# A change to a kernel

A Trainium2 kernel in Tile. Each change is traced through the code before it is run; then its result is given, and at the end why.

## The inputs

From the reference program:

~~~python
kernel_name = 'mk_macaron_d1_jaxref_r4_a65c74'
~~~

The reference program's inputs, by name, type and shape:

~~~text
L0_attn_x: float32 [8, 1024, 256]
L0_attn_gamma_h: float32 [256]
L0_attn_wq_h: float32 [256, 512]
L0_attn_wkv_h: float32 [256, 1024]
L0_attn_wo_h: float32 [512, 256]
L0_attn_ln_g: float32 [256]
L0_attn_ln_b: float32 [256]
L0_attn_wqkv_l: float32 [256, 1536]
L0_attn_wo_l: float32 [512, 256]
L0_attn_rt_q: float32 [256]
L0_attn_rt_kv: float32 [256]
L0_ffn_router_w: float32 [256, 8]
L0_ffn_router_b: float32 [8]
L0_ffn_W1: float32 [8, 256, 128]
L0_ffn_b1: float32 [8, 128]
L0_ffn_W2: float32 [8, 128, 256]
L0_ffn_b2: float32 [8, 256]
~~~

## The kernel

This version passes the check below. Parts that the changes do not touch are left out, as marked.

~~~python
import math
from bisect import insort
from contextlib import ExitStack
import concourse.bacc as bacc
import concourse.bass as bass
import concourse.tile as tile
from concourse import mybir
from concourse.bass import ts
from concourse.masks import make_identity
from concourse._compat import with_exitstack
from concourse.tensor_handle import Tile
F32 = mybir.dt.float32
BF16 = mybir.dt.bfloat16
F16 = mybir.dt.float16
I32 = mybir.dt.int32
AF = mybir.ActivationFunctionType
ALU = mybir.AluOpType
AX = mybir.AxisListType
PSUM = bass.MemoryType.PSUM
DRAM = bass.MemoryType.DRAM
SP = mybir.EngineType.SP
SYNC = mybir.DependencyInfo(mybir.DependencyClass.Sync, mybir.DependencyReason.DATA)
TABLES = (AF.Exp, AF.Gelu)
P = 128
B, N, D = 8, 1024, 256
NT = N // P
KD = D // P
E, FE = 8, 128
H, DH, W = 8, 64, 64
INNER = H * DH
KI = INNER // P
NSEL = 256
HALF = 512
EPS = 1e-5
MASKED = -(2.0**100)
FIRST = ((1,), (2, 3), (4, 5), (6, 7))
LAST = ((0, 1), (2, 3), (4,), (5,), (6,))
EARLY = (7,)
MOST = max(map(len, FIRST + LAST))
def slots(many):
    return (many * 2 * N + E * (P - 1)) // P
WROW = KD * FE + D + 1
PE, DVE, ACT, POOL, DMA = "tensor", "vector", "scalar", "gpsimd", "sync"
ENGINES = (PE, DVE, ACT, POOL, DMA)
LATE, LATE_DMA = 150, 500
SIGNAL = {PE: 45, DVE: 26, ACT: 24, POOL: 24, DMA: 17}
SWITCH = 1295
AHEAD = 40
ROUNDS, MORE = 5, 1.15
RATE = 270.0
TURN = 185
QUARTER = 29
GATE = 3413.0
def span(a):
# ... lines 55 to 62 left out
    row = math.prod(t.shape[1:])
# ... lines 64 to 67 left out
    return (t.name, p, p + steps[0][1], lo, hi)
def free(a):
    return math.prod(a.shape[1:])
class Op:
    def __init__(self, plan, engines, call, outs, ins, kind, **how):
        self.engines, self.call, self.kind, self.how = engines, call, kind, how
        self.outs, self.ins = outs, ins
        self.k, self.group, self.waits, self.made = len(plan.ops), None, (), None
        self.behind = None
        plan.ops.append(self)
    def cost(self, engine):
        kind, how = self.kind, self.how
# ... lines 80 to 103 left out
class Engine:
    def __init__(self, plan, name):
        self.plan, self.name = plan, name
# ... lines 107 to 141 left out
    @staticmethod
    def work(method, out, ins, kw):
        rows, cols, n = ins[0].shape[0], free(ins[0]), free(out)
        if method == "transpose":
# ... lines 146 to 148 left out
        array = (64 if rows <= 64 else 128, 64 if cols <= 64 else 128)
# ... lines 150 to 155 left out
class Plan:
    def __init__(self, tc, draft=None):
        self.tc, self.nc, self.ops = tc, tc.nc, []
        self.tag = {}
        self.draft = draft
        self.banks = 0
        self.loose = []
        for name in ENGINES:
            setattr(self, name, Engine(self, name))
    def pool(self, ctx, name, bufs, **where):
        made = ctx.enter_context(self.tc.tile_pool(name=name, bufs=1, **where))
        shared, count = name not in ("cons", "dram"), {}
        class Pool:
            @staticmethod
            def tile(shape, dtype, tag, name):
                if shared:
                    count[tag] = count.get(tag, -1) + 1
                    tag = f"{tag}.{count[tag] % bufs}"
                t = made.tile(shape, dtype, tag=tag, name=name)
                if shared:
                    self.tag[t.name] = tag
                return t
        return Pool
    def banked(self, ctx, name, bufs, **where):
        made = ctx.enter_context(self.tc.tile_pool(name=name, bufs=1, **where))
        self.banks, ready = bufs, {}
        def make(shape, dtype, tile_name, i):
            return made.tile(shape, dtype, tag=f"{name}.{i}", name=tile_name)
# ... lines 184 to 189 left out
            def tile(shape, dtype, name):
                i = len(self.loose)
                self.loose.append((shape, dtype, name))
                if self.draft:
                    assert self.draft.loose[i] == self.loose[i]
                    return ready[i]
                t = make(shape, dtype, name, 0)
                self.tag[t.name] = i
                return t
        return Pool
    def copy(self, dst, src):
        nc = self.nc
        def call(engine):
            return nc.vector.tensor_copy(dst, src) if engine == DVE else nc.scalar.copy(dst, src)
        return Op(self, (DVE, ACT), call, [dst], [src], "copy")
    def scale(self, dst, by):
        nc = self.nc
        def call(engine):
            return getattr(nc, engine).tensor_tensor(dst, dst, by, op=ALU.mult)
        return Op(self, (DVE, POOL), call, [dst], [dst, by], "mult")
    def count(self, dst, src):
        nc = self.nc
        def call(_):
            with nc.allow_low_precision(reason="whole numbers up to 8"):
                return nc.vector.tensor_reduce(dst, src, axis=AX.X, op=ALU.add)
        return Op(self, (DVE,), call, [dst], [src], "tensor_reduce")
    def numbers(self, index):
        nc, values = self.nc, []
        def call(_):
            made, got = nc.values_load_multi_w_load_instructions(
                index,
                engines=[SP],
                min_val=0,
                max_val=E - 1,
                skip_runtime_bounds_check_because="the experts' numbers are bounded on the chip",
            )
            values.extend(got)
            return made[0]
# ... lines 228 to 232 left out
        def call(_):
            return nc.sync.dma_start(
                out=dst,
                in_=table[bass.ds(values[i], 1), :, :].rearrange("e p c -> (e p) c"),
            )
# ... lines 238 to 252 left out
        seen, tiles = {}, {}
        before = [set() for _ in ops]
# ... lines 255 to 306 left out
    def turned(before):
        after = [[] for _ in before]
        for k, qs in enumerate(before):
            for q in qs:
                after[q].append(k)
        return after
    def in_turn(self, before, result, bank_of):
        place = {k: i for i, (_, k, _) in enumerate(result)}
        before = [set(qs) for qs in before]
        lines = {}
        for i in sorted(range(len(bank_of)), key=lambda i: min(place[k] for k in self.users[i])):
            lines.setdefault(bank_of[i], []).append(i)
        for line in lines.values():
            for i, j in zip(line, line[1:]):
                for k in self.users[j]:
                    before[k].update(self.users[i])
        return before
    def schedule(self, before, after, rank):
        ops = self.ops
        missing = [len(qs) for qs in before]
        ready = [0.0] * len(ops)
        waiting = {e: [] for e in ENGINES}
        for o in ops:
            if not missing[o.k]:
                for e in o.engines:
                    insort(waiting[e], (rank[o.k], o.k))
        now = dict.fromkeys(ENGINES, 0.0)
        table, array, lane, end = None, (128, 128), 0.0, 0.0
# ... lines 335 to 338 left out
        free_at = dict.fromkeys(range(self.banks), 0.0)
        def run(t, work):
            while work > 1e-6:
                while clock[1] + GATE <= t:
                    busy = clock[2] / GATE
                    clock[0] = 1.0 if busy > (0.93 if clock[0] < 1 else 0.52) else 0.5
                    clock[1] += GATE
                    clock[2] = 0.0
                step = min(work / clock[0], clock[1] + GATE - t)
                clock[2] += step
                t += step
                work -= step * clock[0]
            return t
        def next_of(e):
            best, looked = None, 0
            for r, k in waiting[e]:
                how = ops[k].how
                t = max(now[e], ready[k] + SIGNAL[e])
# ... lines 357 to 376 left out
        while len(result) < len(ops):
# ... lines 378 to 380 left out
            for x in o.engines:
                waiting[x].remove((rank[k], k))
            stale = set(o.engines)
            func = o.how.get("func")
# ... lines 385 to 418 left out
            for q in after[k]:
# ... lines 420 to 422 left out
                if not missing[q]:
                    for x in ops[q].engines:
                        insort(waiting[x], (rank[q], q))
                        stale.add(x)
            for x in stale:
                found[x] = next_of(x)
        return end, result, length, bank_of
    def backward(self, before, result, length, bank_of):
        n = len(self.ops)
        before = self.in_turn(before, result, bank_of)
        after = self.turned(before)
        begin, engine = [0.0] * n, [None] * n
# ... lines 435 to 438 left out
        ready, from_end = [0.0] * n, [0.0] * n
        waiting = {e: [] for e in ENGINES}
        for k in range(n):
            if not missing[k]:
                insort(waiting[engine[k]], (-begin[k], -k))
        now = dict.fromkeys(ENGINES, 0.0)
        def next_of(e):
            best = None
            for b, k in waiting[e][:AHEAD]:
                t = max(now[e], ready[-k] - takes[-k])
                place = (t if t > now[e] + 60 else now[e], b, k)
                if best is None or place < best[0]:
                    best = (place, t, -k)
            return best and best[1:]
        found = {e: next_of(e) for e in ENGINES}
        for _ in range(n):
            e = min((e for e in ENGINES if found[e]), key=lambda e: found[e][0])
            t, k = found[e]
            waiting[e].remove((-begin[k], -k))
            now[e] = from_end[k] = t + takes[k]
            stale = {e}
            for q in before[k]:
# ... lines 461 to 466 left out
                if not missing[q]:
                    insort(waiting[x], (-begin[q], -q))
                    stale.add(x)
            for x in stale:
                found[x] = next_of(x)
        return from_end
    def order(self):
        before = self.edges()
        after = self.turned(before)
        this = best = self.schedule(before, after, range(len(self.ops)))
        for _ in range(ROUNDS):
            from_end = self.backward(before, *this[1:])
            this = self.schedule(before, after, [-t for t in from_end])
            best = min(best, this, key=lambda x: x[0])
        self.best = best
        self.opened = list(best[3].items())
        return [(k, e) for _, k, e in best[1]]
    def emit(self, order):
        tc = self.tc
        with tc.manual_schedule():
            for k, e in order:
# ... lines 488 to 490 left out
                for q in o.waits:
                    tc.add_manual_dep(o.made, q.made.name, SYNC, reason="what was sent is there")
# ... lines 493 to 496 left out
def macaron(tc: tile.TileContext, *args):
    with tile.TileContext(bacc.Bacc("TRN2", target_bir_lowering=False, num_devices=1)) as scratch:
        draft = Plan(scratch)
        program(draft, *args)
        order = draft.order()
    plan = Plan(tc, draft)
    program(plan, *args, order=order)
# ... lines 504 to 525 left out
):
    cons = nc.pool(ctx, "cons", 1)
    one = nc.pool(ctx, "one", 1)
    two = nc.pool(ctx, "two", 2)
    three = nc.pool(ctx, "three", 3)
    wpool = nc.pool(ctx, "wpool", 6)
    psim = nc.pool(ctx, "psim", 2, space=PSUM)
# ... lines 533 to 536 left out
    h_a = [dram.tile([N, D], F32, tag=f"h_a{b}", name=f"h_a{b}") for b in range(B)]
    h_b = [dram.tile([N, D], F32, tag=f"h_b{b}", name=f"h_b{b}") for b in range(B)]
    wpk = dram.tile([E, P, WROW], F32, tag="wpk", name="wpk")
    def by_tile(src, b):
        return src[b].rearrange("(t p) d -> p t d", p=P)
    def load(src, name):
        t = cons.tile(list(src.shape), F32, tag=name, name=name)
        nc.scalar.dma_start(out=t, in_=src)
        return t
    x1_0 = one.tile([P, NT, D], F32, tag="x1", name="x1_0at")
    first_loads = []
    def in_line(out, in_, **kw):
        o = nc.sync.dma_start(out=out, in_=in_, **kw)
        o.behind = first_loads[-1] if first_loads else None
        first_loads.append(o)
    def load_x1_0(t):
        in_line(x1_0[:, t : t + 2, :], by_tile(x, 0)[:, t : t + 2, :])
# ... lines 554 to 557 left out
    def all_experts(name, dma_start, between=None):
        t = one.tile([P, 2 * E * D], F32, tag="hbuf", name=name)
# ... lines 560 to 571 left out
    rw_sb = cons.tile([P, KD, 4 * E], F32, tag="rw_sb", name="rw_sb")
    nc.vector.memset(rw_sb, 0.0)
    nc.scalar.dma_start(out=rw_sb[:, :, :E], in_=router_w)
    rb_sb = cons.tile([P, E], F32, tag="rb_sb", name="rb_sb")
# ... lines 576 to 581 left out
    ident = cons.tile([P, P], F32, tag="ident", name="ident")
    make_identity(nc, ident)
    mhalf = cons.tile([P, NT], F32, tag="mhalf", name="mhalf")
    nc.gpsimd.memset(mhalf, -0.5)
    econst = cons.tile([P, 1], F32, tag="econst", name="econst")
    nc.gpsimd.memset(econst, math.e)
    lower = cons.tile([P, E, E], BF16, tag="lower", name="lower")
# ... lines 589 to 598 left out
    later = cons.tile([P, P], BF16, tag="later", name="later")
# ... lines 600 to 609 left out
    ones = cons.tile([P, 1], F32, tag="ones", name="ones")
    nc.gpsimd.memset(ones, 1.0)
    ones_b = cons.tile([P, P], BF16, tag="ones_b", name="ones_b")
    nc.gpsimd.memset(ones_b, 1.0)
    first = cons.tile([P, slots(MOST)], F32, tag="first", name="first")
# ... lines 615 to 621 left out
    place_f = two.tile([P, D], F32, tag="o", name="place_f")[:, :P]
# ... lines 623 to 629 left out
    place = cons.tile([P, P], F16, tag="place", name="place")
    nc.vector.tensor_copy(place, place_f)
    by_row = cons.tile([P, NT], F32, tag="by_row", name="by_row")
    by_part = cons.tile([P, MOST * NT], F32, tag="by_part", name="by_part")
    for t, tiles, parts, base in [(by_row, P, 1, 0)] + [
        (by_part[:, ts(i, NT)], 1, NT, i * N) for i in range(MOST)
    ]:
# ... lines 637 to 643 left out
    b2_sb = two.tile([P, D], F32, tag="o", name="b2_sb")[:96, :]
    nc.vector.memset(b2_sb, 0.0)
    expert = cons.tile([96, 1], F32, tag="expert", name="expert")
# ... lines 647 to 656 left out
    all_sel = cons.tile([96, E], BF16, tag="all_sel", name="all_sel")
    nc.vector.tensor_scalar(all_sel, place_f[:96, :E], expert, None, op0=ALU.is_equal)
    b2_part = two.tile([P, 2 * D], BF16, tag="hrow", name="b2_part")[:96, :D]
    b2_s = cons.tile([96, D], BF16, tag="b2_s", name="b2_s")
# ... lines 661 to 666 left out
    def load_later(src, name):
        t = cons.tile([P, *src.shape[-2:]] if name == "rt_sb" else list(src.shape), F32, tag=name, name=name)
        attention_weights.append((t, src.partition_broadcast(P) if name == "rt_sb" else src))
        return t
    lng_sb = load_later(ln_g, "lng_sb")
    lnb_sb = load_later(ln_b, "lnb_sb")
    wqkv_sb = load_later(wqkv_l, "wqkv_sb")
# ... lines 674 to 678 left out
    gam16 = cons.tile([P, KD], F32, tag="gam16", name="gam16")
    nc.vector.tensor_scalar_mul(gam16, gam_sb, D**0.5)
    evict = nc.copy
    def bank(name):
        return pmm.tile([P, HALF], F32, name=name)
    def stats(src, n):
        st = two.tile([P, NT, 6], F32, tag="st", name=f"st_{n}")
        mv = two.tile([P, NT, 2], F32, tag="mv", name=f"mv_{n}")
        ve = two.tile([P, NT], F32, tag="ve", name=f"ve_{n}")
        rstd = two.tile([P, NT], F32, tag="rstd", name=f"rstd_{n}")
# ... lines 689 to 696 left out
        return mv, rstd
    def normalise(dst, src, mv, rstd, t):
        nc.vector.tensor_scalar(
            dst, src, mv[:, t, 0:1], rstd[:, t : t + 1], op0=ALU.subtract, op1=ALU.mult
        )
    v = one.tile([P, NT, INNER], F32, tag="v", name="v")
    kT = one.tile([P, KI, N], F32, tag="kT", name="kT")
    qT = one.tile([P, KI, N], F32, tag="qT", name="qT")
    light_done, written = [0], {}
    last_tiles, ended = [], [0]
    def sized(pool, shape, dtype, tag, name, most):
        t = pool.tile([shape[0], most], dtype, tag=tag, name=name)
        t = t[:, : math.prod(shape[1:])]
        return t if len(shape) == 2 else t.rearrange("p (a b) -> p a b", a=shape[1])
    def split(at, n):
        shape = list(at.shape)
        low = sized(one, shape, F32, "low", f"low_{n}", 2 * MOST * NT)
        high = sized(one, shape, F32, "high", f"high_{n}", 2 * MOST * NT)
        whole = sized(two, shape, I32, "cmp", f"whole_{n}", 512)
        nc.vector.tensor_copy(whole, at)
        nc.vector.tensor_single_scalar(whole, whole, -P, op=ALU.bitwise_and)
        nc.vector.tensor_copy(high, whole)
        nc.vector.tensor_tensor(low, at, high, op=ALU.subtract)
        return high, low
    def who(dst, high, low, tiles, numbers, starts, stops, n):
# ... lines 722 to 731 left out
        spot = two.tile([P, NT, P], F16, tag="cmp", name=f"spot_{n}")
# ... lines 733 to 744 left out
    def rows(f, src, group, routed):
        many, g = len(group), f"{group[0]}f{f}"
        NS, T = slots(many), many * NT
        ys = passing.tile([MOST * N, D], F32, tag=f"y{f}", name=f"y_{g}")[: many * N, :]
        def small(shape, name, dtype=F32, pool=one):
            most = math.prod(shape[1:]) * MOST // many if T in shape else shape[1]
            return sized(pool, shape, dtype, name, f"{name}_{g}", most)
        lg = small([P, T, E], "lg")
        rank = small([P, T, E], "erank", BF16)
        for i_b, b in enumerate(group):
            n = f"{b}f{f}"
            y = one.tile([P, NT, D], F32, tag="rows", name=f"rows_{n}")
# ... lines 757 to 761 left out
            for hf in range(2):
                yT = one.tile([P, KD, HALF], F32, tag="yTf", name=f"yTf_{n}_{hf}")
# ... lines 764 to 797 left out
        nc.vector.tensor_reduce(tot, cnt, axis=AX.X, op=ALU.add)
# ... lines 799 to 804 left out
        nc.vector.tensor_tensor_scan(end, ones.to_broadcast([P, E]), pad, 0.0, op0=ALU.mult, op1=ALU.add)
# ... lines 806 to 822 left out
        at, best = small([P, 2, T], f"at_{f}", I32, (two, three)[f]), []
        for c in range(2):
            both = two.tile([P, 2, T, E], F32, tag="cmp", name=f"mine_{g}_{c}")
# ... lines 826 to 858 left out
        cmp = two.tile([P, NS, E], F32, tag="cmp", name=f"ends_{g}")
# ... lines 860 to 866 left out
        nc.vector.tensor_reduce(te, cmp, axis=AX.X, op=ALU.add)
# ... lines 868 to 876 left out
    def experts(f, group, routed, results):
        many, n = len(group), f"{group[0]}f{f}"
        NS = slots(many)
        _, _, te_i, sel, rows_of, token = routed[group[0]]
        ys = passing.tile([slots(MOST) * P, D], F32, tag=f"ys{f}", name=f"ys_{n}")[: NS * P, :]
        for q in range(0, NS, 4):
# ... lines 883 to 885 left out
            ph = pexp.tile([P, 4, P], F32, tag="ph", name=f"ph_{n}_{q}")
            for j in range(0, here, 2):
                m = f"{n}_{q}_{j}"
                two_of = min(2, here - j)
                xp = three.tile([P, 2, D], F32, tag="xp", name=f"xp_{m}")
                for i in range(two_of):
# ... lines 892 to 900 left out
                    w = wpool.tile([P, WROW], F32, tag="wt", name=f"wt_{m}_{i}")
# ... lines 902 to 907 left out
                xT = two.tile([P, 2, KD, P], F32, tag="xTe", name=f"xTe_{m}")
# ... lines 909 to 920 left out
            act = two.tile([P, 4, P], F32, tag="act", name=f"act_{n}_{q}")
            for i in range(here):
                nc.scalar.activation(act[:, i, :], ph[:, i, :], AF.Gelu, bias=wt[i][:, WROW - 1 : WROW])
            for j in range(0, here, 2):
# ... lines 925 to 944 left out
                yp = two.tile([P, 2, D], F32, tag="yp", name=f"yp_{m}")
# ... lines 946 to 953 left out
    def better(ls, rank, tiles, n):
        mine = ls.unsqueeze(3).to_broadcast([P, tiles, E, E])
        other = ls.unsqueeze(2).to_broadcast([P, tiles, E, E])
        gt = two.tile([P, tiles, E, E], F32, tag="cmp", name=f"gt_{n}")
        eq = two.tile([P, tiles, E, E], F32, tag="cmp", name=f"eq_{n}")
        nc.vector.tensor_tensor(gt, other, mine, op=ALU.is_gt)
        nc.vector.tensor_tensor(eq, other, mine, op=ALU.is_equal)
        nc.vector.tensor_tensor(
            eq, eq, lower.unsqueeze(1).to_broadcast([P, tiles, E, E]), op=ALU.mult
        )
        nc.vector.tensor_tensor(gt, gt, eq, op=ALU.add)
        nc.count(rank, gt)
# ... lines 966 to 976 left out
        some = 4 * E * tiles
# ... lines 978 to 986 left out
    def softmax(best, name_of):
        e = name_of("gexp")
        nc.vector.tensor_tensor(e, best[1], best[0], op=ALU.subtract)
        ex = name_of("gex")
        nc.gpsimd.tensor_tensor(ex, econst.to_broadcast([P, e.shape[1]]), e, op=ALU.pow)
        gate = name_of("gate0"), name_of("gate1")
        nc.vector.tensor_scalar(e, ex, 1.0, 2.0, op0=ALU.add, op1=ALU.mult)
        nc.vector.reciprocal(gate[0], e)
        nc.vector.tensor_tensor(gate[1], gate[0], ex, op=ALU.mult)
        return gate
    def dense(rows_of, weights, n, yT=None):
        m = len(rows_of)
        w1_of, w2_of = weights
        st = two.tile([P, NT, 6], F32, tag="st", name=f"st_{n}")
        mv = two.tile([P, NT, 2], F32, tag="mv", name=f"mv_{n}")
        ve = two.tile([P, NT], F32, tag="ve", name=f"ve_{n}")
        rstd = two.tile([P, NT], F32, tag="rstd", name=f"rstd_{n}")
# ... lines 1004 to 1008 left out
        if yT is None:
            yT = one.tile([P, KD, HALF], F32, tag="yTf", name=f"yTf_{n}")
        for h in range(m // 2):
            pt = bank(f"pt_{n}_{h}")
            for i in range(2):
                y = two.tile([P, D], F32, tag="y", name=f"y_{n}_{h}_{i}")
# ... lines 1015 to 1020 left out
        logits(lg, yT, two.tile([P, D], F32, tag="y", name=f"turned_{n}"), m, n)
# ... lines 1022 to 1024 left out
        both = two.tile([P, 3, m, E], F32, tag="cmp", name=f"mine_{n}")
# ... lines 1026 to 1039 left out
        for e in range(E):
            ph = pexp.tile([P, 4, P], F32, tag="ph", name=f"ph_{n}_{e}")
# ... lines 1042 to 1050 left out
            act = two.tile([P, 4, P], F32, tag="act", name=f"act_{n}_{e}")
# ... lines 1052 to 1081 left out
    def combine(dst, routed, results, t, n):
        (at, gate), (ys, size) = routed[:2], results
        for c in range(2):
            col = slice(t, t + 1)
            got = three.tile([P, D], F32, tag="got", name=f"got{c}_{n}_{t}")
# ... lines 1087 to 1096 left out
    def last(b, routed, results):
        for t in range(NT):
            o = two.tile([P, D], F32, tag="o", name=f"o_{b}_{t}")
            nc.sync.dma_start(out=o, in_=by_tile(h_b, b)[:, t, :]).waits = completed[b]
            combine(o, routed[b], results[b], t, f"{b}o")
            nc.sync.dma_start(out=by_tile(out, b)[:, t, :], in_=o)
            yield
    def soften(sim, keys, n):
        nmax = three.tile([P, 4], F32, tag="nmax", name=f"nmax_{n}")
        nc.vector.tensor_reduce(
            nmax.rearrange("p (c j) -> p c j", c=2),
            sim.rearrange("p j c k -> p c j k"),
            axis=AX.X,
            op=ALU.max,
            negate=True,
        )
        pool, tag = (one, "ah") if keys > 3 * W else (two, "a")
        a = pool.tile([P, 4, keys], F32, tag=tag, name=f"a_{n}")
        asum = three.tile([P, 4], F32, tag="asum", name=f"asum_{n}")
        for c in range(2):
            for j in range(2):
                i = 2 * c + j
                nc.scalar.activation(
                    a[:, i, :],
                    sim[:, j, c, :],
                    AF.Exp,
                    bias=nmax[:, i : i + 1],
                    accum_out=asum[:, i : i + 1],
                )
        nc.vector.reciprocal(asum, asum)
        nc.scale(a, asum.unsqueeze(2).to_broadcast([P, 4, keys]))
        return a
    def keys_first(a, starts, n):
        pa = bank(f"pa_{n}")
        for i in range(4):
            k = slice(starts[i % 2], starts[i % 2] + P)
            nc.tensor.transpose(pa[:, ts(i, P)], a[:, i, k], ident)
        at = three.tile([P, 4, P], F32, tag="at", name=f"at_{n}")
        evict(at.rearrange("p i q -> p (i q)"), pa)
        return at
    def attend_heavy(qT, q0, kT, v, n, loT):
        for g in range(2):
            sim = psim.tile([P, 2, HALF], F32, tag="sim", name=f"sim_{n}_{g}")
            sim = sim.rearrange("p j (c k) -> p j c k", c=2)
            for c in range(2):
                for j in range(2):
                    r = slice(j * DH, (j + 1) * DH)
                    nc.tensor.matmul(
                        sim[:, j, c, :],
                        qT[r, 2 * g + c, q0 : q0 + P],
                        kT[r, 2 * g + c, :],
                        start=True,
                        stop=True,
                    )
            a = soften(sim, 2 * P, f"{n}_{g}")
            at = [keys_first(a, (kc * P, kc * P), f"{n}_{g}_{kc}") for kc in range(2)]
            pav = bank(f"pav_{n}_{g}")
            for c in range(2):
                for kc in range(2):
                    for j in range(2):
                        hh = (4 * g + 2 * c + j) * DH
                        nc.tensor.matmul(
                            pav[j * DH : (j + 1) * DH, ts(c, P)],
                            v(kc)[:, hh : hh + DH],
                            at[kc][:, 2 * c + j, :],
                            start=(kc == 0),
                            stop=(kc == 1),
                        )
            evict(loT[:, ts(g, 2), :].rearrange("p c q -> p (c q)"), pav[:, : 2 * P])
            yield
    OWN, OTHER = (0, W), (P, 0)
    def windows_beside(t):
        return [w for w in range(2) if (w == 0 and t > 0) or (w == 1 and t + 1 < NT)]
    def scores_light(t, g, n):
        q0 = t * P
        sim = psim.tile([P, 2, HALF], F32, tag="sim", name=f"sim_{n}_{g}")
        sim = sim[:, :, : 6 * W].rearrange("p j (c k) -> p j c k", c=2)
        def score(c, w, j, at, k0, keys):
            some, r = slice(w * W, (w + 1) * W), slice(j * DH, (j + 1) * DH)
            nc.tensor.matmul(
                sim[some, j, c, at : at + keys],
                qT[r, 2 * g + c, q0 + w * W : q0 + (w + 1) * W],
                kT[r, 2 * g + c, k0 : k0 + keys],
                start=True,
                stop=True,
            ).how["work"] = QUARTER * keys / W
        beside = windows_beside(t)
        for w in range(2):
            if w not in beside:
                some = slice(w * W, (w + 1) * W)
                for j in range(2):
                    nc.vector.memset(sim[some, j, :, OTHER[j] : OTHER[j] + W], MASKED)
        for c in range(2):
            apart = []
            for w in range(2):
                for j in range(2):
                    if w in beside and w != j:
                        score(c, w, j, 0, q0 - W * j, 3 * W)
                        continue
                    score(c, w, j, OWN[j], q0, P)
                    if w in beside:
                        apart.append((c, w, j, OTHER[j], q0 - W if w == 0 else q0 + P, W))
            for one_of in apart:
                score(*one_of)
        return soften(sim, 3 * W, f"{n}_{g}")
    def values_light(a, vside, t, g, loT, n):
        at = keys_first(a, OWN, f"{n}_{g}_0")
        pb = bank(f"pb_{n}_{g}")
        for c in range(2):
            pair = a[:, 2 * c : 2 * c + 2, :].rearrange("p j k -> p (j k)")
            nc.tensor.transpose(pb[:, ts(c, P)], pair[:, P : 2 * P], ident)
        bt = two.tile([P, 2, P], F32, tag="bt", name=f"bt_{n}_{g}")
        evict(bt.rearrange("p c q -> p (c q)"), pb[:, : 2 * P])
        pav = bank(f"pav_{n}_{g}")
        beside = windows_beside(t)
        for c in range(2):
            for j in range(2):
                hh = (4 * g + 2 * c + j) * DH
                nc.tensor.matmul(
                    pav[j * DH : (j + 1) * DH, ts(c, P)],
                    v[:, t, hh : hh + DH],
                    at[:, 2 * c + j, :],
                    start=(c == 0),
                    stop=False,
                )
        for c in range(2):
            for w in beside:
                for j in range(2):
                    r = slice(j * DH, (j + 1) * DH)
                    hh = (4 * g + 2 * c + j) * DH
                    q = c * P + w * W
                    if w == j:
                        vs = vside[r, 2 * g + c, :]
                    else:
                        vs = v[r, t + 2 * w - 1, hh : hh + DH]
                    nc.tensor.matmul(
                        pav[r, q : q + W],
                        vs,
                        bt[r, c, w * W : (w + 1) * W],
                        start=False,
                        stop=(c == 1 and w == beside[-1]),
                    )
        evict(loT[:, ts(g, 2), :].rearrange("p c q -> p (c q)"), pav[:, : 2 * P])
    def pc_of(pr, i):
        return pr[:, ts(i, 4 * NT)]
    def front(b, routed, results, xTs, chosen):
        n = f"{b}at"
        x1 = x1_0
        if b:
            x1 = one.tile([P, NT, D], F32, tag="x1", name=f"x1_{n}")
            nc.sync.dma_start(out=x1, in_=by_tile(x, b))
        for t in range(NT):
            if b:
# ... lines 1250 to 1257 left out
        rstd2 = two.tile([P, NT], F32, tag="rstd2", name=f"rstd2_{n}")
# ... lines 1259 to 1263 left out
        xT = one.tile([P, KD, N], F32, tag="xT", name=f"xT_{n}")
        for hf in range(2):
            for h in (2 * hf, 2 * hf + 1):
                pt = bank(f"pt_{n}_{h}")
                for i in range(2):
                    t = 2 * h + i
                    y = two.tile([P, D], F32, tag="y", name=f"y_{n}_{t}")
# ... lines 1271 to 1284 left out
        sc = two.tile([P, 2, NT], F32, tag="sc", name=f"sc_{n}")
        for t in range(NT):
            for r in range(2):
                junk = two.tile([P, D], F32, tag="y", name=f"junk_{n}_{t}_{r}")
# ... lines 1289 to 1299 left out
        work = one.tile([P, 3, 32], F32, tag="work", name=f"work_{n}")
# ... lines 1301 to 1324 left out
        for i in range(8):
            if i == 4:
                nc.vector.tensor_tensor(left, left, behind, op=ALU.add)
            over = two.tile([P, 1024], BF16, tag="cmp", name=f"over_{n}_{i}")[:, : 30 * NT]
# ... lines 1329 to 1335 left out
            many = one.tile([P, 30], BF16, tag="many", name=f"many_{n}_{i}")
# ... lines 1337 to 1357 left out
        taken = one.tile([P, 2, 2, NT], BF16, tag="taken", name=f"taken_{n}")
# ... lines 1359 to 1398 left out
        token = two.tile([P, 2, 2], I32, tag="best", name=f"best_i_{n}")
# ... lines 1400 to 1405 left out
    def heavy(b, chosen, spread):
        n = f"{b}at"
        token = chosen[b]
        hbuf = one.tile([P, 4096], F32, tag="hbuf", name=f"hbuf_{n}")
# ... lines 1410 to 1426 left out
        mv = one.tile([P, 4, 2], F32, tag="hmv", name=f"hmv_{n}")
        st = one.tile([P, 4, 6], F32, tag="hst", name=f"hst_{n}")
# ... lines 1429 to 1431 left out
        rn = two.tile([P, 4], F32, tag="rn", name=f"rn_{n}")
# ... lines 1433 to 1487 left out
        for qt in range(2):
# ... lines 1489 to 1503 left out
            else:
                hrow = two.tile([P, D], F32, tag="hrow", name=f"hrow_{n}_{qt}")
# ... lines 1506 to 1511 left out
    def project(b, xTs, hf):
        n = f"{b}at"
        xT = xTs[b]
        assert light_done[0] >= (16 * b if hf else 16 * b - 6)
        for t in range(4 * hf, 4 * hf + 4):
            pv = bank(f"lv_{n}_{t}")
            for k in range(KD):
                nc.tensor.matmul(
                    pv,
                    xT[:, k, ts(t, P)],
                    wqkv_sb[:, k, 2 * INNER :],
                    start=(k == 0),
                    stop=(k == KD - 1),
                )
            evict(v[:, t, :], pv)
            yield
        for c in range(KI):
            pk = bank(f"lk_{n}_{c}_{hf}")
            for k in range(KD):
                nc.tensor.matmul(
                    pk,
                    wqkv_sb[:, k, INNER + c * P : INNER + (c + 1) * P],
                    xT[:, k, ts(hf, HALF)],
                    start=(k == 0),
# ... lines 1536 to 1548 left out
            nc.scalar.mul(qT[:, c, ts(hf, HALF)], pq, DH**-0.5)
            if c == KI - 1:
                written[hf] = b
                if hf == 1:
                    del xTs[b]
            yield
    def light(b):
        n = f"{b}at"
        has, sides = {}, {}
        last_rows_of = []
        if b == B - 1:
            t = one.tile([P, NT, D], F32, tag="x1", name="x1_last")
# ... lines 1561 to 1563 left out
        def prepare(t):
            ha = three.tile([P, D], F32, tag="ha", name=f"ha_{n}_{t}")
            nc.sync.dma_start(out=ha, in_=by_tile(h_a, b)[:, t, :]).waits = completed.get(b, ())
            vside = two.tile([P, KI, DH], F32, tag="vside", name=f"vside_{n}_{t}")
            for w, src in enumerate((t - 1, t + 1)):
                if 0 <= src < NT:
                    nc.sync.dma_start(
                        out=vside[w * W : (w + 1) * W, :, :],
                        in_=v[(1 - w) * W : (2 - w) * W, src, :].rearrange(
                            "p (c j d) -> p c j d", c=KI, j=2
                        )[:, :, w, :],
                    )
            has[t], sides[t] = ha, vside
        def finish(t, loT):
            po = bank(f"lo_{n}_{t}")
            for c in range(KI):
                nc.tensor.matmul(
                    po[:, :D],
                    loT[:, c, :],
                    wol_sb[:, c, :],
                    start=(c == 0),
                    stop=(c == KI - 1),
                )
            ha = has.pop(t)
            if last_rows_of:
                nc.vector.tensor_tensor(last_rows_of[t], po[:, :D], ha, op=ALU.add)
                ended[0] = t + 1
                return
            nc.vector.tensor_tensor(ha, po[:, :D], ha, op=ALU.add)
            nc.sync.dma_start(out=by_tile(h_b, b)[:, t, :], in_=ha)
        prepare(0)
        waiting = None
        for t in range(NT):
            loT = two.tile([P, KI, P], F32, tag="loT", name=f"loT_{n}_l{t}")
            for g in range(2):
                assert written[0] == b and (t < 3 or written[1] == b)
                a = scores_light(t, g, f"{n}l{t}")
                if waiting is not None:
                    values_light(*waiting)
                    light_done[0] += 1
                    if g == 0:
                        finish(t - 1, waiting[4])
                if g == 0 and t + 1 < NT:
                    prepare(t + 1)
                waiting = (a, sides[t], t, g, loT, f"{n}l{t}")
                yield
        values_light(*waiting)
        light_done[0] += 1
        finish(NT - 1, waiting[4])
# ... lines 1613 to 1615 left out
    def add_heavy(b, h):
        n = f"{b}at"
        sent = []
        for qt in range(2):
            o = nc.gpsimd.indirect_dma_start(
                h,
                bass.IndirectOffsetOnAxis(ap=chosen[b][:, 0, qt : qt + 1], axis=0),
                spread[b][qt],
                None,
                bounds_check=N - 1,
                compute_op=ALU.add,
            )
            o.group = f"sent_{n}"
            sent.append(o)
        completed[b] = sent
    def first_dense():
        tiles = [x1_0[:, t, :] for t in range(NT)]
        for hf in range(2):
            yT = qT[:, :KD, ts(hf, HALF)]
            yield from dense(tiles[4 * hf : 4 * hf + 4], experts_0, f"0f0_{hf}", yT)
    def last_dense(c, last_weights):
        if not last_weights:
            last_weights.extend(all_experts("experts_1", nc.sync.dma_start))
        assert ended[0] >= 2 * c + 2
        yield from dense(last_tiles[2 * c : 2 * c + 2], last_weights, f"7f1_{c}")
        for t in (2 * c, 2 * c + 1):
            nc.sync.dma_start(out=by_tile(out, B - 1)[:, t, :], in_=last_tiles[t])
        yield
    routed, results = ({}, {}), ({}, {})
    xTs, chosen, spread, completed = {}, {}, {}, {}
    def first_rows(group):
        return rows(0, x, group, routed[0])
    def first_experts(group):
        yield from experts(0, group, routed[0], results[0])
    def front_of(b):
        if b < B:
            yield from front(b, routed[0], results[0], xTs, chosen)
    def heavy_of(b):
        if b < B:
            yield from heavy(b, chosen, spread)
    def project_of(b, hf):
        if b < B:
            yield from project(b, xTs, hf)
    def last_rows(group):
        return rows(1, h_b, group, routed[1])
    def last_experts(group):
        yield from experts(1, group, routed[1], results[1])
    def last_sum(b):
        if b >= 0:
            yield from last(b, routed[1], results[1])
    def attention_loads():
        for t, src in attention_weights:
            in_line(t, src)
        yield
    def steps(group):
        return 5 * len(group) + 4, -(-slots(len(group)) // 4)
    sides = []
    for group in FIRST:
        a, z = steps(group)
        at = group[0] - 2
# ... lines 1676 to 1691 left out
        at = b - 0.28 if b in EARLY else b
# ... lines 1693 to 1700 left out
        at = B - 1 + (4 * c + 5) / 17
# ... lines 1702 to 1706 left out
    for _, _, stage in sorted(order_of, key=lambda o: o[:2]):
        next(stage, None)
    assert all(next(stage, None) is None for stage, _, _, _ in sides)
    if order:
        nc.emit(order)
def kernel(**inputs):
# ... lines 1713 to 1715 left out
    def rows(a):
        a = np.asarray(a)
        return a.reshape(-1, P, a.shape[-1]).transpose(1, 0, 2)
    def column(a):
        return np.asarray(a).reshape(-1, P).T
    at = {k[len("L0_attn_") :]: v for k, v in inputs.items() if k.startswith("L0_attn_")}
# ... lines 1722 to 1742 left out
    for name, a in given.items():
        a = np.ascontiguousarray(a)
        arrays[f"in_{name}"] = a
        args.append(
            nc.dram_tensor(f"in_{name}", a.shape, mybir.dt.from_np(a.dtype), kind="ExternalInput").ap()
        )
    args.append(nc.dram_tensor("out_x", (B, N, D), F32, kind="ExternalOutput").ap())
# ... lines 1750 to 1754 left out
~~~

## The check

Each version is built for the chip and then run in the instruction-level simulator with its race detector on. The run must end, and the outputs must be finite and agree with the reference within bounds. A version can fail by a data race, a semaphore race, a deadlock, NaN or inf, wrong values, a read of memory that it has not written, or a refusal by the build. The simulator fills memory that was never written with NaN and refuses most reads of bytes that still belong to an earlier tile. Tile gives a tile its slot at its first write; tiles of one tag take their slots in the order in which the code first writes them, while other ready work may be reordered; a deadlock over slots is found when the kernel is built.

## Change 1, to the kernel above

~~~diff
--- before.py
+++ after.py
@@ -1103,53 +1103,60 @@
             yield
     def soften(sim, keys, n):
         nmax = three.tile([P, 4], F32, tag="nmax", name=f"nmax_{n}")
-        nc.vector.tensor_reduce(
-            nmax.rearrange("p (c j) -> p c j", c=2),
-            sim.rearrange("p j c k -> p c j k"),
-            axis=AX.X,
-            op=ALU.max,
-            negate=True,
-        )
-        pool, tag = (one, "ah") if keys > 3 * W else (two, "a")
-        a = pool.tile([P, 4, keys], F32, tag=tag, name=f"a_{n}")
+        light = keys == 3 * W
+        by_head = nmax.rearrange("p (j c) -> p j c", j=2)
+        if light:
+            nc.vector.tensor_reduce(by_head, sim, axis=AX.X, op=ALU.max, negate=True)
+            sim = [sim[:, j] for j in range(2)]
+        else:
+            for j in range(2):
+                nc.vector.tensor_reduce(
+                    by_head[:, j], sim[j], axis=AX.X, op=ALU.max, negate=True
+                )
+        pool, tag = (two, "a") if light else (one, "ah")
+        parts = keys // W if light else 1
+        a = pool.tile([P, parts, 4, keys // parts], F32, tag=tag, name=f"a_{n}")
         asum = three.tile([P, 4], F32, tag="asum", name=f"asum_{n}")
         for c in range(2):
             for j in range(2):
-                i = 2 * c + j
+                i = 2 * j + c
                 nc.scalar.activation(
-                    a[:, i, :],
-                    sim[:, j, c, :],
+                    a[:, :, i, :],
+                    sim[j][:, c, :].rearrange("p (b k) -> p b k", b=parts),
                     AF.Exp,
                     bias=nmax[:, i : i + 1],
                     accum_out=asum[:, i : i + 1],
                 )
         nc.vector.reciprocal(asum, asum)
-        nc.scale(a, asum.unsqueeze(2).to_broadcast([P, 4, keys]))
+        if light:
+            by = asum.unsqueeze(1).unsqueeze(3).to_broadcast([P, parts, 4, W])
+        else:
+            a = a[:, 0]
+            by = asum.unsqueeze(2).to_broadcast([P, 4, keys])
+        nc.scale(a, by)
         return a
-    def keys_first(a, starts, n):
+    def keys_first(a, k, n):
         pa = bank(f"pa_{n}")
         for i in range(4):
-            k = slice(starts[i % 2], starts[i % 2] + P)
-            nc.tensor.transpose(pa[:, ts(i, P)], a[:, i, k], ident)
+            nc.tensor.transpose(pa[:, ts(i, P)], a[:, i, ts(k, P)], ident)
         at = three.tile([P, 4, P], F32, tag="at", name=f"at_{n}")
         evict(at.rearrange("p i q -> p (i q)"), pa)
         return at
     def attend_heavy(qT, q0, kT, v, n, loT):
         for g in range(2):
-            sim = psim.tile([P, 2, HALF], F32, tag="sim", name=f"sim_{n}_{g}")
-            sim = sim.rearrange("p j (c k) -> p j c k", c=2)
+            sim = [bank(f"sim_{n}_{g}_{j}").rearrange("p (c k) -> p c k", c=2) for j in range(2)]
             for c in range(2):
                 for j in range(2):
                     r = slice(j * DH, (j + 1) * DH)
                     nc.tensor.matmul(
-                        sim[:, j, c, :],
+                        sim[j][:, c, :],
                         qT[r, 2 * g + c, q0 : q0 + P],
                         kT[r, 2 * g + c, :],
                         start=True,
                         stop=True,
                     )
             a = soften(sim, 2 * P, f"{n}_{g}")
-            at = [keys_first(a, (kc * P, kc * P), f"{n}_{g}_{kc}") for kc in range(2)]
+            at = [keys_first(a, kc, f"{n}_{g}_{kc}") for kc in range(2)]
             pav = bank(f"pav_{n}_{g}")
             for c in range(2):
                 for kc in range(2):
@@ -1158,18 +1165,20 @@
                         nc.tensor.matmul(
                             pav[j * DH : (j + 1) * DH, ts(c, P)],
                             v(kc)[:, hh : hh + DH],
-                            at[kc][:, 2 * c + j, :],
+                            at[kc][:, 2 * j + c, :],
                             start=(kc == 0),
                             stop=(kc == 1),
                         )
             evict(loT[:, ts(g, 2), :].rearrange("p c q -> p (c q)"), pav[:, : 2 * P])
             yield
-    OWN, OTHER = (0, W), (P, 0)
+    def half(i):
+        return slice(i * W, (i + 1) * W)
     def windows_beside(t):
         return [w for w in range(2) if (w == 0 and t > 0) or (w == 1 and t + 1 < NT)]
     def scores_light(t, g, n):
         q0 = t * P
         sim = psim.tile([P, 2, HALF], F32, tag="sim", name=f"sim_{n}_{g}")
+        room = sim[:, :, 6 * W :]
         sim = sim[:, :, : 6 * W].rearrange("p j (c k) -> p j c k", c=2)
         def score(c, w, j, at, k0, keys):
             some, r = slice(w * W, (w + 1) * W), slice(j * DH, (j + 1) * DH)
@@ -1185,58 +1194,51 @@
             if w not in beside:
                 some = slice(w * W, (w + 1) * W)
                 for j in range(2):
-                    nc.vector.memset(sim[some, j, :, OTHER[j] : OTHER[j] + W], MASKED)
+                    nc.vector.memset(sim[some, j, :, P:], MASKED)
         for c in range(2):
-            apart = []
             for w in range(2):
                 for j in range(2):
-                    if w in beside and w != j:
-                        score(c, w, j, 0, q0 - W * j, 3 * W)
-                        continue
-                    score(c, w, j, OWN[j], q0, P)
-                    if w in beside:
-                        apart.append((c, w, j, OTHER[j], q0 - W if w == 0 else q0 + P, W))
-            for one_of in apart:
-                score(*one_of)
-        return soften(sim, 3 * W, f"{n}_{g}")
-    def values_light(a, vside, t, g, loT, n):
-        at = keys_first(a, OWN, f"{n}_{g}_0")
-        pb = bank(f"pb_{n}_{g}")
-        for c in range(2):
-            pair = a[:, 2 * c : 2 * c + 2, :].rearrange("p j k -> p (j k)")
-            nc.tensor.transpose(pb[:, ts(c, P)], pair[:, P : 2 * P], ident)
+                    score(c, w, j, 0, q0, 3 * W if w and w in beside else P)
+            if 0 in beside:
+                for j in range(2):
+                    score(c, 0, j, P, q0 - W, W)
+        return soften(sim, 3 * W, f"{n}_{g}"), room
+    def values_light(a, pav, t, g, loT, n):
+        pa, pb = bank(f"pa_{n}_{g}"), bank(f"pb_{n}_{g}")
+        for i in range(6):
+            to = pa[:, ts(i, P)] if i < 4 else pb[:, ts(i - 4, P)]
+            pair = a[:, i // 2, i % 2 * 2 : i % 2 * 2 + 2, :].rearrange("p c k -> p (c k)")
+            nc.tensor.transpose(to, pair, ident)
+        at = three.tile([P, 4, P], F32, tag="at", name=f"at_{n}_{g}")
+        evict(at.rearrange("p i q -> p (i q)"), pa)
         bt = two.tile([P, 2, P], F32, tag="bt", name=f"bt_{n}_{g}")
-        evict(bt.rearrange("p c q -> p (c q)"), pb[:, : 2 * P])
-        pav = bank(f"pav_{n}_{g}")
+        evict(bt.rearrange("p j q -> p (j q)"), pb[:, : 2 * P])
         beside = windows_beside(t)
-        for c in range(2):
-            for j in range(2):
-                hh = (4 * g + 2 * c + j) * DH
-                nc.tensor.matmul(
-                    pav[j * DH : (j + 1) * DH, ts(c, P)],
-                    v[:, t, hh : hh + DH],
-                    at[:, 2 * c + j, :],
-                    start=(c == 0),
-                    stop=False,
-                )
-        for c in range(2):
-            for w in beside:
+        def value(c, j, of, w, rhs, q, **flags):
+            at = w * 2 * P + g * P + j * DH
+            nc.tensor.matmul(
+                pav[half(j), c, q], v[half(c), of, at : at + DH], rhs, **flags
+            ).how["work"] = QUARTER * free(rhs) / W
+        for w in range(2):
+            for c in range(2):
                 for j in range(2):
-                    r = slice(j * DH, (j + 1) * DH)
-                    hh = (4 * g + 2 * c + j) * DH
-                    q = c * P + w * W
-                    if w == j:
-                        vs = vside[r, 2 * g + c, :]
-                    else:
-                        vs = v[r, t + 2 * w - 1, hh : hh + DH]
-                    nc.tensor.matmul(
-                        pav[r, q : q + W],
-                        vs,
-                        bt[r, c, w * W : (w + 1) * W],
+                    value(
+                        c, j, t, w, at[half(c), 2 * w + j, :], slice(0, P), start=(w == 0), stop=False
+                    )
+        for w in beside:
+            for c in range(2):
+                for j in range(2):
+                    value(
+                        c,
+                        j,
+                        t + 2 * w - 1,
+                        1 - w,
+                        bt[half(c), j, half(w)],
+                        half(w),
                         start=False,
-                        stop=(c == 1 and w == beside[-1]),
+                        stop=(w == beside[-1]),
                     )
-        evict(loT[:, ts(g, 2), :].rearrange("p c q -> p (c q)"), pav[:, : 2 * P])
+        evict(loT[:, ts(g, 2), :], pav)
     def pc_of(pr, i):
         return pr[:, ts(i, 4 * NT)]
     def front(b, routed, results, xTs, chosen):
@@ -1515,14 +1517,17 @@
         assert light_done[0] >= (16 * b if hf else 16 * b - 6)
         for t in range(4 * hf, 4 * hf + 4):
             pv = bank(f"lv_{n}_{t}")
-            for k in range(KD):
-                nc.tensor.matmul(
-                    pv,
-                    xT[:, k, ts(t, P)],
-                    wqkv_sb[:, k, 2 * INNER :],
-                    start=(k == 0),
-                    stop=(k == KD - 1),
-                )
+            for w in range(2):
+                for k in range(KD):
+                    for c in range(2):
+                        of = wqkv_sb[:, k, 2 * INNER :].rearrange("p (g c i) -> p g c i", g=2, c=2)
+                        nc.tensor.matmul(
+                            pv[half(c), ts(w, 2 * P)],
+                            xT[:, k, t * P + w * W : t * P + (w + 1) * W],
+                            of[:, :, c, :],
+                            start=(k == 0),
+                            stop=(k == KD - 1),
+                        )
             evict(v[:, t, :], pv)
             yield
         for c in range(KI):
@@ -1554,7 +1559,7 @@
             yield
     def light(b):
         n = f"{b}at"
-        has, sides = {}, {}
+        has = {}
         last_rows_of = []
         if b == B - 1:
             t = one.tile([P, NT, D], F32, tag="x1", name="x1_last")
@@ -1564,16 +1569,7 @@
         def prepare(t):
             ha = three.tile([P, D], F32, tag="ha", name=f"ha_{n}_{t}")
             nc.sync.dma_start(out=ha, in_=by_tile(h_a, b)[:, t, :]).waits = completed.get(b, ())
-            vside = two.tile([P, KI, DH], F32, tag="vside", name=f"vside_{n}_{t}")
-            for w, src in enumerate((t - 1, t + 1)):
-                if 0 <= src < NT:
-                    nc.sync.dma_start(
-                        out=vside[w * W : (w + 1) * W, :, :],
-                        in_=v[(1 - w) * W : (2 - w) * W, src, :].rearrange(
-                            "p (c j d) -> p c j d", c=KI, j=2
-                        )[:, :, w, :],
-                    )
-            has[t], sides[t] = ha, vside
+            has[t] = ha
         def finish(t, loT):
             po = bank(f"lo_{n}_{t}")
             for c in range(KI):
@@ -1597,7 +1593,7 @@
             loT = two.tile([P, KI, P], F32, tag="loT", name=f"loT_{n}_l{t}")
             for g in range(2):
                 assert written[0] == b and (t < 3 or written[1] == b)
-                a = scores_light(t, g, f"{n}l{t}")
+                a, room = scores_light(t, g, f"{n}l{t}")
                 if waiting is not None:
                     values_light(*waiting)
                     light_done[0] += 1
@@ -1605,7 +1601,7 @@
                         finish(t - 1, waiting[4])
                 if g == 0 and t + 1 < NT:
                     prepare(t + 1)
-                waiting = (a, sides[t], t, g, loT, f"{n}l{t}")
+                waiting = (a, room, t, g, loT, f"{n}l{t}")
                 yield
         values_light(*waiting)
         light_done[0] += 1
~~~

### Trace

1. Hunks in order.
 - `soften`: `nmax` index becomes `2*j + c`. The light case has one reduce, the heavy case one per `j`. `a` becomes `[P, parts, 4, keys/parts]` in the same tags ("a", "ah").
 - `keys_first`: takes a block index and is now heavy only.
 - `attend_heavy`: scores go to two `bank` tiles of `pmm` instead of one `psim` tile.
 - `scores_light`: `room = sim[:, :, 6*W:]`; both heads use the same key layout (own tile 0..127, other window 128..191).
 - `values_light`: six pair transposes, `pav` in `room`, 64-row matmuls.
 - `project`: `v` becomes partition = (c, token in window), column = (w, g, j, d).
 - `light` and `prepare`: `vside` and its DMAs go; `waiting` carries `room`.

2. Score coverage.
 - t=0: `beside=[1]`. The memset covers `sim[0:64, j, :, 128:192]`. w=0 writes columns 0..127 and w=1 writes 0..191 from keys 0..191. All 192 columns are written on every row.
 - t=3: w=0 writes 0..127 from key 384, then `score(c, 0, j, P, q0 - W, W)` writes 128..191 from key 320. w=1 takes keys 384..575. The last needs the second half of `kT`, which `written[1] == b` asserts for t >= 3.
 - t=7: w=1 writes only 0..127, and the memset fills 128..191 of rows 64..127. w=0's other window starts at key 832.
 - Every query window gets previous, own and next window. The masked part gives exp of a hugely negative number, which is 0.

3. Softmax shapes, light.
 - `by_head` is `[P,2,2]` and `sim` is `[P,2,2,192]`, both in order (j, c).
 - The activation reads `[P,3,64]` and writes `a[:, :, i, :]`, also `[P,3,64]`, with bias column i=2j+c. The accumulated sum covers all 192 keys.
 - `by` goes `[P,1,4,1]` to `[P,3,4,64]`, the shape of `a`. That is three free dimensions, as many as `better` gives the Vector engine. The pool engine may take this op too; its operands are SBUF, and the extra dimension fits the 4-D operand layout.

4. Softmax shapes, heavy. `sim[j]` is `[P,2,256]` and is reduced into `by_head[:, j]`, which is `[P,2]`. parts=1, so `a[:, 0]` is `[P,4,256]`. `keys_first` takes `ts(kc, P)`, and the value matmul reads `at[kc][:, 2 * j + c, :]`, the same index as the activation. `hh` still names head 4g+2c+j. Consistent.

5. Does the new transposed layout meet the new `v`?
 - Transpose i reads part i//2 and j=i%2, with columns (c, k). `at[half(c), 2*w + j, :]` therefore holds keys of own window w on partitions 64c..64c+63. `bt[half(c), j, :]` holds the other window.
 - `project`: the output at `pv[half(c), ts(w, 2*P)]` has the 64 tokens of window w on rows 64c.. and columns g*128+i, taken from weight column g*256+c*128+i. With i=j*64+d that is head 4g+2c+j.
 - `value` reads column `w * 2 * P + g * P + j * DH`. For g=1, w=1, j=1 that is 448..511, inside 512.
 - Beside: w=0 reads tile t-1, window 1; w=1 reads tile t+1, window 0. Both are right, and contraction rows agree on `half(c)`.

6. Is `v` present and not overwritten too early? Values of t=3 read `v[:, 4]`. They are issued in trips (3, g=1) and (4, g=0), after the assertion on `written[1]`. Projection of the next sequence's first half needs `light_done >= 16*b - 6`, ten of sixteen done, so t=0..4 are finished. The rest start at t=5, reading `v[:, 4]` and up, while the first half replaces only 0..3. Removing `vside` removes its copies, and no printed reader remains.

7. Written-bits in `room`.
 - Columns 384..511 of bank c receive `pav`. The (c, j) group lies in bank c, partitions 64j..64j+63, so the four groups occupy different bank × quadrant sets.
 - w=0 opens with start over 128 columns, w=1 adds over the same 128, and the beside ones add to 64 of them. A start clears bits over the bank in its quadrants, but the score data is already consumed: `at` depends on `a`, which needed all scores. No later start hits that bank in the same quadrants before the evict.
 - At t=0 only w=1 has a beside term; the other columns are complete from the own tile. The evict reads all of `[P,2,128]`, every element written.

8. Row tiles. The Trainium skill's PSUM page warns that different row tiles must not write one bank at the same time. Scores come from row half j and go to bank j (heavy: separate tiles). Values come from row half c and go to bank c. Projection contracts over all 128 rows. No pair of row tiles in one of these streams shares a bank. Passing from scores to values goes through ScalarE and an evict, a data chain.

9. Written-bits in `pv`. In one bank and the same quadrants, window 0's columns 0..255 and window 1's 256..511 form two groups. In program order w=0 completes k=0,1 before w=1 starts, so the clear leaves finished data. Could the plan's reordering put w=1's start between w=0's k=0 and k=1? That would turn the add into an overwrite. `edges` and `span` are partly left out. The heavy `pav` has the same form (c=0 with kc=0,1, then c=1 with a new start, disjoint columns of the same quadrants), and the old light `pav` needed its c=0 start before its c=1 non-start on disjoint columns. Those results required ordering by something wider than exact columns, or a favourable schedule. This is likely safe but not proved.

10. Ring of `sim`. With two slots, scores k+1 need the slot of k-1. `values_light` for k-1 is written in trip k, after scores k and before scores k+1. Its evict thus precedes the new first write, so no cycle arises.

11. Banks of `pmm`. Heavy now opens two at once where it used `psim`. Each closes after two activations, which need the single "ah" slot, freed by the preceding transposes, which need a bank. `po` can hold a bank while waiting for the second half of `loT`. Light no longer takes a bank for `pav`. In program order each demand is met: both sims close before `keys_first` opens. Whether the greedy draft schedule can trap itself rests on `next_of`, `schedule` and `banked`, partly left out. The pool's bank count is not printed either.

12. Operand legality. Transposes take contiguous `[P,128]` slices. The evict of `room` is fp32 PSUM to SBUF with equal shapes. The projection's moving operand is `[P,2,128]` against a `[64,256]` output: 256 elements each, one bank, step-1 runs. The 64-column output starts at partition 0 or 64, a legal column tile. The new memset is fp32 on VectorE. The Trainium skill names nothing these break.

13. Weighing. Indices, layouts, bits and lifetimes agree on the printed lines. The riskiest new access is the accumulation into `room` beside the scores; `start=(w == 0)` per (bank c, half j), with all scores already consumed, closes it. The residual risks are the ordering of the two `pv` groups and bank pressure from heavy scores, both in unseen lines. The forecast is a pass.

Verdict before the run: it passes the check (chance of passing: 77 in 100).

### Result

The version passed the check.

## Why change 1 passed

A near version failed with a data race:

~~~text
PsumBankConflict: PSUM bank conflict (core 0): PE WRITE(sim_0atl0_0_1871) and the earlier PE WRITE(sim_0atl0_0_1871) both use PSUM bank 0, partitions 0-31, and nothing orders them: the earlier instruction is PE instruction #605 and engine PE is only synchronized with PE instructions through #596. PSUM collision: two Tensor Engine matmuls from different row tiles (stationary operands at SBUF partitions 0 and 64, tiling mode 64x64) write the same PSUM bank quadrant (partitions 0-63 and 0-63) without ordering. The PE array runs different row tiles of one tiling mode concurrently; on trn2 this is NRT error 1004 (PSUM_COLLISION) at 4 or more fp32 columns per matmul and silently wrong sums at 1-2  [cut]
~~~

From that version to this one (the hunks that bear on the fault; 7 others are left out):

~~~diff
--- before.py
+++ after.py
@@ -1115,5 +1115,6 @@
                 )
         pool, tag = (two, "a") if light else (one, "ah")
-        a = pool.tile([P, 4, keys], F32, tag=tag, name=f"a_{n}")
+        parts = keys // W if light else 1
+        a = pool.tile([P, parts, 4, keys // parts], F32, tag=tag, name=f"a_{n}")
         asum = three.tile([P, 4], F32, tag="asum", name=f"asum_{n}")
         for c in range(2):
@@ -1190,55 +1194,48 @@
             if w not in beside:
                 some = slice(w * W, (w + 1) * W)
-                for c in range(2):
-                    nc.vector.memset(sim[some, :, c, OTHER[c] : OTHER[c] + W], MASKED)
+                for j in range(2):
+                    nc.vector.memset(sim[some, j, :, P:], MASKED)
         for c in range(2):
-            apart = []
             for w in range(2):
                 for j in range(2):
-                    if w in beside and w != c:
-                        score(c, w, j, 0, q0 - W * c, 3 * W)
-                        continue
-                    score(c, w, j, OWN[c], q0, P)
-                    if w in beside:
-                        apart.append((c, w, j, OTHER[c], q0 - W if w == 0 else q0 + P, W))
-            for one_of in apart:
-                score(*one_of)
+                    score(c, w, j, 0, q0, 3 * W if w and w in beside else P)
+            if 0 in beside:
+                for j in range(2):
+                    score(c, 0, j, P, q0 - W, W)
         return soften(sim, 3 * W, f"{n}_{g}"), room
-    def values_light(a, pav, vside, t, g, loT, n):
-        at = keys_first(a, OWN, f"{n}_{g}_0")
-        pb = bank(f"pb_{n}_{g}")
-        for j in range(2):
-            pair = a[:, 2 * j : 2 * j + 2, :].rearrange("p c k -> p (c k)")
-            nc.tensor.transpose(pb[:, ts(j, P)], pair[:, P : 2 * P], ident)
+    def values_light(a, pav, t, g, loT, n):
+        pa, pb = bank(f"pa_{n}_{g}"), bank(f"pb_{n}_{g}")
+        for i in range(6):
+            to = pa[:, ts(i, P)] if i < 4 else pb[:, ts(i - 4, P)]
+            pair = a[:, i // 2, i % 2 * 2 : i % 2 * 2 + 2, :].rearrange("p c k -> p (c k)")
+            nc.tensor.transpose(to, pair, ident)
+        at = three.tile([P, 4, P], F32, tag="at", name=f"at_{n}_{g}")
+        evict(at.rearrange("p i q -> p (i q)"), pa)
         bt = two.tile([P, 2, P], F32, tag="bt", name=f"bt_{n}_{g}")
         evict(bt.rearrange("p j q -> p (j q)"), pb[:, : 2 * P])
         beside = windows_beside(t)
-        def value(c, j, lhsT, rhs, q, **flags):
-            nc.tensor.matmul(pav[half(j), c, q], lhsT, rhs, **flags).how["work"] = (
-                QUARTER * free(rhs) / W
-            )
-        for k in range(2):
+        def value(c, j, of, w, rhs, q, **flags):
+            at = w * 2 * P + g * P + j * DH
+            nc.tensor.matmul(
+                pav[half(j), c, q], v[half(c), of, at : at + DH], rhs, **flags
+            ).how["work"] = QUARTER * free(rhs) / W
+        for w in range(2):
             for c in range(2):
                 for j in range(2):
-                    r, hh = half(k ^ c), (4 * g + 2 * c + j) * DH
                     value(
-                        c,
-                        j,
-                        v[r, t, hh : hh + DH],
-                        at[r, 2 * j + c, :],
-                        slice(0, P),
-                        start=(k == 0),
-                        stop=False,
+                        c, j, t, w, at[half(c), 2 * w + j, :], slice(0, P), start=(w == 0), stop=False
                     )
         for w in beside:
             for c in range(2):
                 for j in range(2):
-                    hh = (4 * g + 2 * c + j) * DH
-                    if w == c:
-                        vs = vside[half(c), 2 * g + j, :]
-                    else:
-                        vs = v[half(c), t + 2 * w - 1, hh : hh + DH]
                     value(
-                        c, j, vs, bt[half(c), j, half(w)], half(w), start=False, stop=(w == beside[-1])
+                        c,
+                        j,
+                        t + 2 * w - 1,
+                        1 - w,
+                        bt[half(c), j, half(w)],
+                        half(w),
+                        start=False,
+                        stop=(w == beside[-1]),
                     )
         evict(loT[:, ts(g, 2), :], pav)
@@ -1521,12 +1518,15 @@
         for t in range(4 * hf, 4 * hf + 4):
             pv = bank(f"lv_{n}_{t}")
-            for k in range(KD):
-                nc.tensor.matmul(
-                    pv,
-                    xT[:, k, ts(t, P)],
-                    wqkv_sb[:, k, 2 * INNER :],
-                    start=(k == 0),
-                    stop=(k == KD - 1),
-                )
+            for w in range(2):
+                for k in range(KD):
+                    for c in range(2):
+                        of = wqkv_sb[:, k, 2 * INNER :].rearrange("p (g c i) -> p g c i", g=2, c=2)
+                        nc.tensor.matmul(
+                            pv[half(c), ts(w, 2 * P)],
+                            xT[:, k, t * P + w * W : t * P + (w + 1) * W],
+                            of[:, :, c, :],
+                            start=(k == 0),
+                            stop=(k == KD - 1),
+                        )
             evict(v[:, t, :], pv)
             yield
~~~

The easiest place to break was the 64-row value matmuls that write `pav`, the room beside the scores. Both PSUM banks of `room` are indexed by `c`, so bank `c`, output half `j` must be fed from one row half only. The passing `value` reads `v[half(c), of, at : at + DH]` with `at[half(c), 2 * w + j, :]` or `bt[half(c), j, half(w)]`, so own and neighbouring windows all come from half `c`. Two changes make that possible. `project` writes `pv[half(c), ts(w, 2 * P)]`, putting both windows' tokens for head pair `c` on rows of half `c`. The `parts` layout of `a` lets one transpose put `c` on partitions.

The near version used `r = half(k ^ c)`. For c=0, j=0 it wrote `pav[half(0), 0, ...]` from rows 0..63 at k=0 and from rows 64..127 at k=1, both into one bank and quadrants. The message says the same: `sim_0atl0_0_1871`, bank 0, stationary operands at partitions 0 and 64, mode 64x64. It does not name the source lines, so the k=0/k=1 pair is likely; k=1 against the following beside matmul from half 0 is the other candidate. Scores are not it: row half `j` goes to bank `j`. The deciding rule stands in the message and in the Trainium skill's PSUM page: different row tiles of one tiling mode must not write one bank quadrant together.

The trace in hindsight. The forecast was right. Step 8 decided it: "Values come from row half c and go to bank c", resting on step 5's layout check. Step 13 ranks the accumulation into `room` as riskiest and closes it with `start=(w == 0)`. That line guards written-bits, while the near failure turned on which row half feeds the bank, already closed in step 8. Step 9 (order of the two `pv` groups) and step 11 (banks of `pmm`) rested on left-out lines. The pass settles both for the simulated schedule, though nothing about the chip.

To carry over. When a full-height matmul is split into 64-row ones that accumulate, list for each PSUM bank and output quadrant the SBUF row half of every contributing stationary operand. If two halves meet there in one tiling mode, an ordering must separate them, or the operand's layout must place all contributions on one half, or the halves must go to different banks or output quadrants.
